# A change to a kernel

A Trainium2 kernel in Tile for eight cores. Each change is traced through the code before it is run; then its result is given, and at the end why.

## The inputs

From the reference program:

~~~python
kernel_name = 'mk_seq_postln_d1_jaxref_r8_1f2560'
_drawn_inputs = setup_float32
def setup_float32(seed: int=0):
    np.random.seed(seed)
    _w = jnp.asarray
    def _L0_attn_setup():
        import jax, jax.numpy as jnp
        import numpy as np
        import math
        NUM_HEADS = 16
        key = jax.random.key(0)
        ks = jax.random.split(key, 5)
        B, S, D = (2, 256, 256)
        scale = 1.0 / math.sqrt(D)
        return {'x': jax.random.normal(ks[0], (B, S, D), dtype=jnp.float32), 'Wq': jax.random.normal(ks[1], (D, D), dtype=jnp.float32) * scale, 'Wk': jax.random.normal(ks[2], (D, D), dtype=jnp.float32) * scale, 'Wv': jax.random.normal(ks[3], (D, D), dtype=jnp.float32) * scale, 'Wp': jax.random.normal(ks[4], (D, D), dtype=jnp.float32) * scale}
    _L0_attn_in = _L0_attn_setup()
    def _L0_ffn_setup():
        import jax, jax.numpy as jnp
        import numpy as np
        H, I, E, K = (256, 96, 8, 2)
        NUM_LOADED = 8
        key = jax.random.key(0)
        ks = jax.random.split(key, 5)
        scale = 0.02
        return {'hidden_states': jax.random.normal(ks[0], (2, 128, H), dtype=jnp.float32), 'router_w': jax.random.normal(ks[1], (E, H), dtype=jnp.float32) * scale, 'gate_w': jax.random.normal(ks[2], (E, I, H), dtype=jnp.float32) * scale, 'up_w': jax.random.normal(ks[3], (E, I, H), dtype=jnp.float32) * scale, 'down_w': jax.random.normal(ks[4], (E, H, I), dtype=jnp.float32) * scale}
    _L0_ffn_in = _L0_ffn_setup()
    _d = {'L0_attn_x': _L0_attn_in['x'], 'L0_attn_Wq': _L0_attn_in['Wq'], 'L0_attn_Wk': _L0_attn_in['Wk'], 'L0_attn_Wv': _L0_attn_in['Wv'], 'L0_attn_Wp': _L0_attn_in['Wp'], 'L0_ffn_router_w': _L0_ffn_in['router_w'], 'L0_ffn_gate_w': _L0_ffn_in['gate_w'], 'L0_ffn_up_w': _L0_ffn_in['up_w'], 'L0_ffn_down_w': _L0_ffn_in['down_w']}
    _x0 = _d['L0_attn_x']
    _d['L0_attn_x'] = jax.random.normal(jax.random.fold_in(jax.random.key(0), 1), (2, 512, 256), dtype=_x0.dtype)
    del _x0
    return _d
def setup_float32(seed=0):
    import zlib
    import numpy as np
    out = dict(_drawn_inputs(seed))
    spreads = {}
    factors = {'L0_ffn_router_w': 8.0,
     'L0_ffn_gate_w': 7.777,
     'L0_ffn_up_w': 7.713,
     'L0_ffn_down_w': 7.692}
    for name, (base, spread) in spreads.items():
        noise = np.random.default_rng([zlib.crc32(name.encode()), seed]).standard_normal(out[name].shape)
        drawn = base * np.exp(spread * noise) if base else spread * noise
        out[name] = jnp.asarray(drawn.astype(out[name].dtype))
    for name, factor in factors.items():
        out[name] = (out[name] * factor).astype(out[name].dtype)
    return out
def setup_inputs():
    return {k: jnp.asarray(v).astype(jnp.bfloat16) for k, v in setup_float32(0).items()}
~~~

## The kernel

This version passes the check below. Lines that stand in the diff are not repeated here, as marked.

~~~python
import concourse.bass as bass
import concourse.tile as tile
from concourse import mybir
from concourse.libnrt import (
    PhysicalAddress,
    get_dma_mask_from_physical,
    logical_to_physical_core_id,
)
# ... lines 9 to 38 stand in the diff
                base = arm.logical - rank
                node = arm.node_id_4
                def addr(r):
                    return PhysicalAddress.from_phys(
                        logical_to_physical_core_id(base + r, node), node_id=node
                    )
                dst = addr(0)
                if rank != 0:
                    m = get_dma_mask_from_physical(arm.pa.phys, dst.phys)
                    cc.remote_dma(
                        every[:, rank, :],
                        y[:],
                        remote_sem=recv,
                        pid=dst.pnc,
                        routing_id=dst.rid,
                        dma_engine_mask=m,
                    )
                else:
                    cc.wait_entry_barrier(synchronizes=[every[:]])
                    n = sum(
                        get_dma_mask_from_physical(addr(r).phys, dst.phys).bit_count()
                        for r in range(1, 8)
                    )
                    cc.wait_inc(recv, n, acquire=[every[:]])
        o0 = out[0, :, :].rearrange("(i j) d -> i j d", j=4)
        o1 = out[1, :, :].rearrange("(i j) d -> i j d", j=4)
# ... lines 65 to 357 stand in the diff
~~~

## The check

Each version is built for the chip and then run in the instruction-level simulator with its race detector on. The run must end, and the outputs must be finite and agree with the reference within bounds. A version can fail by a data race, a semaphore race, a deadlock, NaN or inf, wrong values, a read of memory that it has not written, or a refusal by the build. The simulator fills memory that was never written with NaN and refuses most reads of bytes that still belong to an earlier tile. Tile gives a tile its slot at its first write; tiles of one tag take their slots in the order in which the code first writes them, while other ready work may be reordered; a deadlock over slots is found when the kernel is built.

## Change 1, to the kernel above

~~~diff
--- before.py
+++ after.py
@@ -9,30 +9,33 @@
 BF = mybir.dt.bfloat16
 HF = mybir.dt.float16
 F32 = mybir.dt.float32
+I32 = mybir.dt.int32
+U32 = mybir.dt.uint32
 ALU = mybir.AluOpType
 ACTF = mybir.ActivationFunctionType
+AX = mybir.AxisListType
 EPS = 1e-5
+NEG = -1e30
+SE = (256 * EPS) ** 0.5
+ZLO, ZHI = 1e-30, 1e30
+WARM = 44
 def input_shard_spec():
     return {"L0_attn_x": ("core_a", None, None)}
 def kernel(tc, ins, outs):
     nc = tc.nc
     out = outs[0]
-    x = ins["L0_attn_x"]
-    wq, wk, wv, wp = (ins["L0_attn_W" + c] for c in "qkvp")
-    rw = ins["L0_ffn_router_w"]
-    gw, uw, dw = ins["L0_ffn_gate_w"], ins["L0_ffn_up_w"], ins["L0_ffn_down_w"]
     group = [list(range(8))]
     with (
         tc.sbuf_pool(name="c", bufs=1) as cp,
-        tc.psum_pool(name="ps", bufs=5) as pS,
+        tc.psum_pool(name="ps", bufs=4) as pS,
         tc.psum_pool(name="pt", bufs=2) as pT,
         tc.psum_pool(name="po", bufs=1) as pO,
     ):
         every = cp.tile([128, 8, 256], BF, name="every")
         y = cp.tile([128, 256], BF, name="y")
-        nc.gpsimd.memset(every[:].bitcast(mybir.dt.uint32), 0)
+        nc.vector.memset(every[:].bitcast(U32), 0)
         with tc.collective(replica_groups=group, shared_outs=[every[:]], sems=1) as cc:
-            _body(nc, tc, cp, pS, pT, pO, x, wq, wk, wv, wp, rw, gw, uw, dw, y)
+            Layer(tc, cp, pS, pT, pO, ins, y).run()
             (recv,) = cc.sems
             for arm in tc.SwitchCoreId([mybir.EngineType.Pool]):
                 rank = arm.logical % 8
@@ -65,293 +68,448 @@
         nc.sync.dma_start(out=o0[:, 0, :], in_=y[:])
         nc.scalar.dma_start(out=o1, in_=every[:, 4:8, :])
         nc.sync.dma_start(out=o0[:, 1:4, :], in_=every[:, 1:4, :])
-def _body(nc, tc, cp, pS, pT, pO, x, wq, wk, wv, wp, rw, gw, uw, dw, y):
-    V, A, G, T, SP = nc.vector, nc.scalar, nc.gpsimd, nc.tensor, nc.sync
-    def sb(shape, dt, name):
-        return cp.tile(shape, dt, name=name)
-    xs = sb([128, 4, 256], BF, "xs")
-    SP.dma_start(out=xs[:], in_=x[0, :, :].rearrange("(p j) d -> p j d", j=4))
-    wn = {}
-    for k, w, e in (("k", wk, A), ("q", wq, SP), ("v", wv, A), ("p", wp, SP)):
-        wn[k] = sb([128, 2, 256], BF, "w" + k)
-        e.dma_start(out=wn[k][:], in_=w[:, :].rearrange("(b p) d -> p b d", p=128))
-    gn = sb([128, 6, 256], BF, "gn")
-    un = sb([128, 6, 256], BF, "un")
-    dn = sb([128, 2, 768], BF, "dn")
-    rn = sb([8, 256], BF, "rn")
-    SP.dma_start(
-        out=gn[:], in_=gw[:, :, :].rearrange("e i d -> (e i) d").rearrange("(t p) d -> p t d", p=128)
-    )
-    SP.dma_start(
-        out=un[:], in_=uw[:, :, :].rearrange("e i d -> (e i) d").rearrange("(t p) d -> p t d", p=128)
-    )
-    for hb in range(2):
-        G.dma_start(
-            out=dn[:, hb, :].rearrange("p (e i) -> p e i", e=8),
-            in_=dw[:, hb * 128 : hb * 128 + 128, :].rearrange("e p i -> p e i"),
+def head_slot(s, c, r):
+    return s // 2, 4 * c + 2 * (s % 2) + r
+class Layer:
+    def __init__(self, tc, cp, pS, pT, pO, ins, y):
+        self.tc, self.nc = tc, tc.nc
+        self.cp, self.pS, self.pT, self.pO = cp, pS, pT, pO
+        self.ins, self.y = ins, y
+    def sb(self, shape, dt, name):
+        return self.cp.tile(shape, dt, name=name)
+    def s_bank(self, name, shape=(128, 512), dt=F32):
+        return self.pS.tile(list(shape), dt, name=name, tag="s")
+    def t_bank(self, name, shape=(128, 1024), dt=BF):
+        return self.pT.tile(list(shape), dt, name=name, tag="t")
+    def run(self):
+        self.load()
+        self.constants()
+        self.project()
+        self.early()
+        self.attention()
+        self.weights()
+        w2, r2, rz = self.rest(self.O, "m")
+        bad = self.check(rz)
+        nc = self.nc
+        flag = nc.values_load(
+            bad[0:1, 0:1],
+            engines=[
+                mybir.EngineType.PE,
+                mybir.EngineType.Activation,
+                mybir.EngineType.DVE,
+                mybir.EngineType.Pool,
+            ],
+            min_val=0,
+            max_val=1,
         )
-    G.dma_start(out=rn[:], in_=rw[:, :])
-    id32 = sb([128, 128], F32, "id32")
-    G.memset(id32[:], 0.0)
-    G.affine_select(
-        out=id32[:], in_=id32[:], compare_op=ALU.not_equal, fill=1.0, base=0,
-        pattern=[[-1, 128]], channel_multiplier=1,
-    )
-    idb = sb([128, 128], BF, "idb")
-    V.tensor_copy(idb[:], id32[:])
-    idh = sb([128, 128], HF, "idh")
-    V.tensor_copy(idh[:], id32[:])
-    cen = sb([128, 2, 256], BF, "cen")
-    G.memset(cen[:], -1.0 / 256)
-    for a in range(2):
-        V.tensor_scalar(
-            out=cen[:, a, a * 128 : a * 128 + 128], in0=id32[:], scalar1=-1.0 / 256, scalar2=None, op0=ALU.add
+        with self.tc.If(flag > 0, preferred_fallthrough_block=False):
+            O = self.attention_true_max()
+            w2b, r2b, _ = self.rest(O, "f")
+            nc.vector.tensor_copy(w2[:], w2b[:])
+            nc.vector.tensor_copy(r2[:], r2b[:])
+        nc.vector.tensor_scalar(out=self.y[:], in0=w2[:, 0:256], scalar1=r2[:], scalar2=None, op0=ALU.mult)
+    def load(self):
+        nc, sb, ins = self.nc, self.sb, self.ins
+        V, A, G, SP = nc.vector, nc.scalar, nc.gpsimd, nc.sync
+        x = ins["L0_attn_x"][0, :, :].rearrange("(p j) d -> p j d", j=4)
+        self.xs = [sb([128, 2, 256], BF, f"xs{i}") for i in range(2)]
+        SP.dma_start(out=self.xs[0][:], in_=x[:, 0:2, :])
+        A.dma_start(out=self.xs[1][:], in_=x[:, 2:4, :])
+        self.wn = {}
+        for k, e in (("k", SP), ("q", A), ("v", SP), ("p", SP)):
+            self.wn[k] = sb([128, 2, 256], BF, "w" + k)
+            e.dma_start(out=self.wn[k][:], in_=ins["L0_attn_W" + k][:, :].rearrange("(b p) d -> p b d", p=128))
+        self.gn = sb([128, 6, 256], BF, "gn")
+        self.un = sb([128, 6, 256], BF, "un")
+        self.dn = sb([128, 2, 768], BF, "dn")
+        self.rn = sb([8, 256], BF, "rn")
+        for t, k in ((self.gn, "gate"), (self.un, "up")):
+            SP.dma_start(
+                out=t[:],
+                in_=ins[f"L0_ffn_{k}_w"][:, :, :].rearrange("e i d -> (e i) d").rearrange("(t p) d -> p t d", p=128),
+            )
+    def constants(self):
+        nc, sb = self.nc, self.sb
+        V, A, G = nc.vector, nc.scalar, nc.gpsimd
+        idb = self.idb = sb([128, 128], BF, "idb")
+        G.memset(idb[:].bitcast(U32), 0)
+        G.affine_select(
+            out=idb[:], in_=idb[:], compare_op=ALU.not_equal, fill=1.0, base=0,
+            pattern=[[-1, 128]], channel_multiplier=1,
         )
-    M0 = sb([128, 32, 4], F32, "M0")
-    G.memset(M0[:], 1.0)
-    for jj in range(4):
-        sl = M0[32 * jj : 32 * jj + 32].rearrange("p a b -> p (a b)")
-        G.affine_select(
-            out=sl, in_=sl, compare_op=ALU.is_ge, fill=0.0, base=-jj, pattern=[[1, 128]], channel_multiplier=-4
+        G.dma_start(out=self.rn[:], in_=self.ins["L0_ffn_router_w"][:, :])
+        nm0 = sb([128, 32, 4], F32, "nm0")
+        G.memset(nm0[:], 0.0)
+        for jj in range(4):
+            sl = nm0[32 * jj : 32 * jj + 32].rearrange("p a b -> p (a b)")
+            G.affine_select(
+                out=sl, in_=sl, compare_op=ALU.is_ge, fill=NEG, base=-jj, pattern=[[1, 128]], channel_multiplier=-4
+            )
+        dw = self.ins["L0_ffn_down_w"]
+        for hb in range(2):
+            G.dma_start(
+                out=self.dn[:, hb, :].rearrange("p (e i) -> p e i", e=8),
+                in_=dw[:, hb * 128 : hb * 128 + 128, :].rearrange("e p i -> p e i"),
+            )
+        self.Vs = sb([128, 4, 16, 17], HF, "Vs")
+        G.memset(self.Vs[:, :, :, 16:17], 1.0)
+        self.PT = []
+        for kt in range(4):
+            self.PT.append(sb([128, 16, 128], BF, f"PT{kt}"))
+            if kt:
+                G.memset(self.PT[kt][:].bitcast(U32)[:, :, 0 : 16 * kt], 0)
+        self.one = sb([128, 1], F32, "one")
+        G.memset(self.one[:], 1.0)
+        self.ones = sb([1, 128], F32, "ones")
+        G.memset(self.ones[:], 1.0)
+        self.se = sb([1, 1], F32, "se")
+        G.memset(self.se[:], SE)
+        self.mh = sb([128, 1], F32, "mh")
+        G.memset(self.mh[:], -0.5)
+        idh = self.idh = sb([128, 128], HF, "idh")
+        V.tensor_copy(idh[:], idb[:])
+        cen = self.cen = sb([128, 2, 256], BF, "cen")
+        V.memset(cen[:], -1.0 / 256)
+        for a in range(2):
+            V.tensor_scalar(
+                out=cen[:, a, a * 128 : a * 128 + 128], in0=idb[:], scalar1=-1.0 / 256, scalar2=None, op0=ALU.add
+            )
+        pm = self.pm = sb([128, 2], F32, "pm")
+        V.reduce_sum(out=pm[:], in_=idb[:].rearrange("p (a r e) -> p r a e", r=2, e=16), axis=AX.XY)
+        self.jv = nc.vector.partition_id() % 4
+        nm = self.nm = sb([128, 32], BF, "nm")
+        V.tensor_copy(nm[:].unsqueeze(2), nm0[:, :, bass.ds(self.jv, 1)])
+        ab = self.ab = sb([128, 1], F32, "ab")
+    def project(self):
+        nc, sb, idb = self.nc, self.sb, self.idb
+        V, A, G, T = nc.vector, nc.scalar, nc.gpsimd, nc.tensor
+        self.O = [self.pO.tile([128, 512], F32, name=f"O{c}", tag=f"o{c}") for c in range(2)]
+        with self.tc.high_priority(offset=-100000):
+            for i in range(WARM):
+                T.matmul(self.O[1][:, 256:384], idb[:], idb[:], start=True, stop=True, skip_group_check=True)
+        xp = [self.t_bank(f"xp{c}", (128, 4, 128)) for c in range(2)]
+        for j in range(4):
+            for c in range(2):
+                T.transpose(xp[c][:, j, :], self.xs[j // 2][:, j % 2, c * 128 : c * 128 + 128], idb[:])
+        xT = [sb([128, 4, 4, 32], BF, f"xT{c}") for c in range(2)]
+        xq = self.xq = [sb([128, 4, 32], BF, f"xq{c}") for c in range(2)]
+        for c in range(2):
+            (A.copy if c else V.tensor_copy)(
+                xT[c][:].rearrange("p k j q -> p j k q"), xp[c][:].rearrange("p j (k q) -> p j k q", k=4)
+            )
+        for c in range(2):
+            V.tensor_copy(xq[c][:].unsqueeze(2), xT[c][:, :, bass.ds(self.jv, 1), :])
+        xTf = [t[:].rearrange("p k j q -> p (k j q)") for t in xT]
+        xqf = self.xqf = [t[:].rearrange("p k q -> p (k q)") for t in xq]
+        def wtrans(k, eng):
+            ps = self.s_bank("w" + k, (128, 2, 256), BF)
+            for db in range(2):
+                for eb in range(2):
+                    T.transpose(
+                        ps[:, db, eb * 128 : eb * 128 + 128], self.wn[k][:, eb, db * 128 : db * 128 + 128], idb[:]
+                    )
+            t = sb([128, 2, 256], BF, f"W{k}T")
+            eng(t[:], ps[:])
+            return t
+        WkT = wtrans("k", V.tensor_copy)
+        WqT = wtrans("q", A.copy)
+        K0, K1 = self.K0, self.K1 = sb([128, 2, 128], HF, "K0"), sb([128, 2, 384], HF, "K1")
+        ps = self.s_bank("k0", (128, 2, 128))
+        for c in range(2):
+            for db in range(2):
+                T.matmul(ps[:, c, :], WkT[:, db, c * 128 : c * 128 + 128], xTf[db][:, 0:128], start=db == 0, stop=db == 1)
+        A.copy(K0[:], ps[:])
+        Qb = self.Qb = sb([128, 2, 2, 128], HF, "Qb")
+        for par in range(2):
+            ps = self.s_bank(f"q{par}", (128, 2, 128))
+            for c in range(2):
+                for db in range(2):
+                    T.matmul(ps[:, c, :], WqT[:, db, c * 128 : c * 128 + 128], xqf[db], start=db == 0, stop=db == 1)
+            if par:
+                A.mul(Qb[:, :, par, :], ps[:], self.pm[:, par : par + 1])
+            else:
+                V.tensor_scalar(
+                    out=Qb[:, :, par, :], in0=ps[:], scalar1=self.pm[:, par : par + 1], scalar2=None, op0=ALU.mult
+                )
+        for c in range(2):
+            ps = self.t_bank(f"k1{c}", (128, 384), F32)
+            for db in range(2):
+                T.matmul(ps[:], WkT[:, db, c * 128 : c * 128 + 128], xTf[db][:, 128:512], start=db == 0, stop=db == 1)
+            V.tensor_copy(K1[:, c, :], ps[:])
+        WvT = wtrans("v", V.tensor_copy)
+        for k2 in range(2):
+            ps = self.t_bank(f"v{k2}", (128, 512), F32)
+            for kk in range(2):
+                kt = 2 * k2 + kk
+                for db in range(2):
+                    T.matmul(
+                        ps[:, kk * 256 : kk * 256 + 256], xTf[db][:, kt * 128 : kt * 128 + 128], WvT[:, db, :],
+                        start=db == 0, stop=db == 1,
+                    )
+            V.tensor_copy(
+                self.Vs[:, 2 * k2 : 2 * k2 + 2, :, 0:16].rearrange("p k h e -> p (k h) e"),
+                ps[:].rearrange("p (k e) -> p k e", e=16),
+            )
+    def early(self):
+        pass
+    def scores(self, out, s, c, kt, qs, **kw):
+        rows = slice(32 * s, 32 * s + 32)
+        k = self.K0[rows, c, :] if kt == 0 else self.K1[rows, c, kt * 128 - 128 : kt * 128]
+        self.nc.tensor.matmul(out, k, self.Qb[rows, c, :, qs], **kw)
+    def attention(self):
+        nc = self.nc
+        V, A, G, T = nc.vector, nc.scalar, nc.gpsimd, nc.tensor
+        PT, Vs, O = self.PT, self.Vs, self.O
+        first = [True, True]
+        def unit(s, kts):
+            ps = self.s_bank(f"s{s}{kts[0]}")
+            off = 0
+            views = []
+            st = True
+            for kt in kts:
+                nq = 128 - 32 * kt
+                v = ps[:, off : off + 4 * nq].rearrange("p (c r q) -> p c r q", c=2, r=2)
+                for c in range(2):
+                    self.scores(v[:, c], s, c, kt, slice(32 * kt, 128), start=st, stop=False, skip_group_check=True)
+                    st = False
+                views.append((kt, nq, v))
+                off += 4 * nq
+            for kt, nq, v in views:
+                T.matmul(
+                    v[:, :, :, 0:32].rearrange("p c r q -> p (c r) q"), self.idb[:],
+                    self.nm[:].unsqueeze(1).broadcast_to([128, 4, 32]), start=False, stop=True, skip_group_check=True,
+                )
+            for kt, nq, v in views:
+                pt = PT[kt][:].rearrange("p (c g r) q -> p c g r q", c=2, r=2)[:, :, s]
+                A.activation(pt[:, :, :, 32 * kt : 128], v, ACTF.Exp, scale=0.25)
+            for kt, nq, v in views:
+                for c in range(2):
+                    for r in range(2):
+                        G2, g = head_slot(s, c, r)
+                        T.matmul(
+                            O[G2][:, 17 * g : 17 * g + 17], PT[kt][:, 8 * c + 2 * s + r, :],
+                            Vs[:, kt, 8 * c + 2 * s + r, :], start=first[G2], stop=kt == 3, skip_group_check=True,
+                        )
+                        first[G2] = False
+        for G2 in range(2):
+            for kts in ((0,), (1,), (2, 3)):
+                for s in (2 * G2, 2 * G2 + 1):
+                    unit(s, kts)
+        A.activation(self.ab[:], self.one[:], ACTF.Silu)
+    def weights(self):
+        nc, sb, idb, cen = self.nc, self.sb, self.idb, self.cen
+        V, A, G, T = nc.vector, nc.scalar, nc.gpsimd, nc.tensor
+        wp = sb([128, 2, 256], BF, "wpp")
+        for a in range(2):
+            G.tensor_copy(
+                wp[:, a, :].rearrange("p (g c k) -> p g c k", g=2, c=2),
+                self.wn["p"][:, a, :].rearrange("p (c g k) -> p g c k", g=2, c=2),
+            )
+        rt = self.t_bank("rt", (128, 2, 8))
+        for db in range(2):
+            T.transpose(rt[:, db, :], self.rn[:, db * 128 : db * 128 + 128], idb[0:8, 0:8])
+        rT = sb([128, 2, 8], BF, "rT")
+        V.tensor_copy(rT[:], rt[:])
+        rp = self.t_bank("rp", (128, 2, 8), F32)
+        for db in range(2):
+            for a in range(2):
+                T.matmul(rp[:, db, :], cen[:, a, db * 128 : db * 128 + 128], rT[:, a, :], start=a == 0, stop=a == 1)
+        RT = self.RT = [sb([128, 2, 8], BF, f"RT{i}") for i in range(2)]
+        V.tensor_copy(RT[0][:], rp[:])
+        V.tensor_tensor(out=RT[1][:], in0=rp[:], in1=RT[0][:], op=ALU.subtract)
+        pr = self.t_bank("pr", (128, 2, 8), F32)
+        for db in range(2):
+            n = 0
+            for a in range(2):
+                for i in range(2):
+                    T.matmul(
+                        pr[:, db, :], wp[:, a, db * 128 : db * 128 + 128], RT[i][:, a, :], start=n == 0, stop=n == 3
+                    )
+                    n += 1
+        PR = self.PR = [sb([128, 2, 8], HF, f"PR{i}") for i in range(2)]
+        V.tensor_copy(PR[0][:], pr[:])
+        V.tensor_tensor(out=PR[1][:], in0=pr[:], in1=PR[0][:], op=ALU.subtract)
+        WpT = self.WpT = sb([128, 2, 256], HF, "WpT")
+        ps = self.t_bank("wpc", (128, 512), F32)
+        for db in range(2):
+            for a in range(2):
+                T.matmul(
+                    ps[:, db * 256 : db * 256 + 256], wp[:, a, db * 128 : db * 128 + 128], cen[:, a, :],
+                    start=a == 0, stop=a == 1,
+                )
+        V.tensor_copy(WpT[:].rearrange("p d e -> p (d e)"), ps[:])
+        gT = self.gT = sb([128, 2, 768], BF, "gT")
+        uT = self.uT = sb([128, 2, 768], BF, "uT")
+        for nat, dst in ((self.gn, gT), (self.un, uT)):
+            for db in range(2):
+                w = self.t_bank("gu")
+                for t in range(6):
+                    T.transpose(w[:, t * 128 : t * 128 + 128], nat[:, t, db * 128 : db * 128 + 128], idb[:])
+                V.tensor_copy(dst[:, db, :], w[:, 0:768])
+        dT = self.dT = sb([128, 6, 256], BF, "dT")
+        for j2 in range(3):
+            ps = self.t_bank("dps", (128, 512), F32)
+            for jj in range(2):
+                j = 2 * j2 + jj
+                for hb in range(2):
+                    T.matmul(
+                        ps[:, jj * 256 : jj * 256 + 256], self.dn[:, hb, j * 128 : j * 128 + 128], cen[:, hb, :],
+                        start=hb == 0, stop=hb == 1,
+                    )
+            A.copy(dT[:, 2 * j2 : 2 * j2 + 2, :].rearrange("p j d -> p (j d)"), ps[:])
+    def rest(self, O, p):
+        nc, idb, cen, xqf = self.nc, self.idb, self.cen, self.xqf
+        sb = lambda shape, dt, name: self.sb(shape, dt, p + name)
+        V, A, G, T = nc.vector, nc.scalar, nc.gpsimd, nc.tensor
+        WpT, RT, PR = self.WpT, self.RT, self.PR
+        rz = sb([128, 16, 1], F32, "rz")
+        on = [sb([128, 8, 16], HF, f"on{c}") for c in range(2)]
+        oT = [sb([128, 128], HF, f"oT{c}") for c in range(2)]
+        for c in range(2):
+            Ov = O[c][:, 0:136].rearrange("p (h e) -> p h e", e=17)
+            V.reciprocal(rz[:, 8 * c : 8 * c + 8], Ov[:, :, 16:17])
+            V.tensor_tensor(
+                out=on[c][:], in0=Ov[:, :, 0:16], in1=rz[:, 8 * c : 8 * c + 8].broadcast_to([128, 8, 16]), op=ALU.mult
+            )
+            ops = self.t_bank(f"{p}ops{c}", (128, 128), HF)
+            T.transpose(ops[:], on[c][:].rearrange("p h e -> p (h e)"), self.idh[:])
+            V.tensor_copy(oT[c][:], ops[:])
+        zt = [self.s_bank(f"{p}zt{b}", (128, 128)) for b in range(2)]
+        ap = self.s_bank(p + "ap", (128, 257))
+        L = self.t_bank(p + "L", (128, 8), F32)
+        for b in range(2):
+            for a in range(2):
+                T.matmul(zt[b][:], cen[:, a, b * 128 : b * 128 + 128], xqf[a], start=a == 0, stop=False)
+        for a in range(2):
+            T.matmul(ap[:, 0:256], xqf[a], cen[:, a, :], start=a == 0, stop=False, skip_group_check=True)
+        T.matmul(ap[:, 256:257], self.ones[:], self.se[:], start=False, stop=False, skip_group_check=True)
+        for a in range(2):
+            for i in range(2):
+                T.matmul(L[:], xqf[a], RT[i][:, a, :], start=a + i == 0, stop=False)
+        for c in range(2):
+            for b in range(2):
+                T.matmul(zt[b][:], WpT[:, c, b * 128 : b * 128 + 128], oT[c][:], start=False, stop=c == 1)
+            T.matmul(ap[:, 0:256], oT[c][:], WpT[:, c, :], start=False, stop=c == 1, skip_group_check=True)
+            for i in range(2):
+                T.matmul(L[:], oT[c][:], PR[i][:, c, :], start=False, stop=c + i == 2)
+        zT = [sb([128, 128], BF, f"zT{b}") for b in range(2)]
+        V.tensor_copy(zT[0][:], zt[0][:])
+        A.copy(zT[1][:], zt[1][:])
+        junk = sb([128, 257], F32, "junk")
+        var = sb([128, 1], F32, "var")
+        A.activation(junk[:], ap[:], ACTF.Square, scale=1.0 / 16, accum_out=var[:])
+        r = sb([128, 1], F32, "r")
+        G.tensor_tensor(out=r[:], in0=var[:], in1=self.mh[:], op=ALU.pow)
+        m8 = sb([128, 8], F32, "m8")
+        V.max(out=m8[:], in_=L[:])
+        nb = sb([128, 1], F32, "nb")
+        V.tensor_scalar(out=nb[:], in0=m8[:, 0:1], scalar1=m8[:, 1:2], scalar2=-0.5, op0=ALU.add, op1=ALU.mult)
+        dL = sb([128, 8], F32, "dL")
+        V.tensor_scalar(out=dL[:], in0=L[:], scalar1=nb[:], scalar2=None, op0=ALU.add)
+        mk0 = sb([128, 8], F32, "mk0")
+        V.tensor_scalar(out=mk0[:], in0=L[:], scalar1=m8[:, 1:2], scalar2=0.5, op0=ALU.is_ge, op1=ALU.mult)
+        th = sb([128, 8], F32, "th")
+        A.activation(th[:], dL[:], ACTF.Tanh, scale=r[:])
+        mk = sb([128, 8], F32, "mk")
+        V.tensor_scalar(out=mk[:], in0=mk0[:], scalar1=r[:], scalar2=None, op0=ALU.mult)
+        rc = sb([128, 8, 1], BF, "rc")
+        V.scalar_tensor_tensor(
+            out=rc[:].rearrange("p e o -> p (e o)"), in0=th[:], scalar=1.0, in1=mk[:], op0=ALU.add, op1=ALU.mult
         )
-    jv = nc.vector.partition_id() % 4
-    mask = sb([128, 32], BF, "mask")
-    V.tensor_copy(mask[:].unsqueeze(2), M0[:, :, bass.ds(jv, 1)])
-    PT = []
-    for kt in range(4):
-        PT.append(sb([128, 16, 128], BF, f"PT{kt}"))
-        if kt:
-            G.memset(PT[kt][:, :, 0 : 32 * kt], 0.0)
-    Vs = sb([128, 4, 16, 17], HF, "Vs")
-    G.memset(Vs[:, :, :, 16:17], 1.0)
-    WqT = sb([128, 2, 2, 256], BF, "WqT")
-    G.memset(WqT[:], 0.0)
-    def wide(name):
-        return pT.tile([128, 1024], BF, name="tr_" + name, tag="t")
-    xp = wide("x")
-    xpv = xp[:].rearrange("p (c j q) -> p c j q", c=2, j=4)
-    for c in range(2):
-        for j in range(4):
-            T.transpose(xpv[:, c, j, :], xs[:, j, c * 128 : c * 128 + 128], idb[:])
-    xT = sb([128, 2, 4, 4, 32], BF, "xT")
-    for c in range(2):
+        zr = sb([128, 256], F32, "zr")
+        fp = self.s_bank(p + "fp", (128, 256))
+        sg = [sb([128, 384], BF, f"sg{f}") for f in range(2)]
+        su = [sb([128, 4, 96], BF, f"su{f}") for f in range(2)]
+        hs = [sb([128, 4, 96], BF, f"h{f}") for f in range(2)]
+        hT = [sb([128, 3, 128], BF, f"hT{f}") for f in range(2)]
+        gp, up = [None] * 2, [None] * 2
+        for f in range(2):
+            sl = slice(384 * f, 384 * f + 384)
+            gp[f] = self.s_bank(f"{p}g{f}", (128, 384))
+            up[f] = self.s_bank(f"{p}u{f}", (128, 384)) if f == 0 else self.t_bank(f"{p}u{f}", (128, 384), F32)
+            for ps, w in ((gp[f], self.gT), (up[f], self.uT)):
+                for b in range(2):
+                    T.matmul(ps[:], zT[b][:], w[:, b, sl], start=b == 0, stop=b == 1)
+            A.activation(sg[f][:], gp[f][:], ACTF.Silu, scale=r[:])
+            V.tensor_tensor(
+                out=su[f][:].rearrange("p e i -> p (e i)"), in0=up[f][:], in1=sg[f][:], op=ALU.mult
+            )
+        A.mul(zr[:], ap[:, 0:256], r[:])
+        for f in range(2):
+            (V if f else G).tensor_tensor(
+                out=hs[f][:], in0=su[f][:], in1=rc[:, 4 * f : 4 * f + 4].broadcast_to([128, 4, 96]), op=ALU.mult
+            )
+            hp = self.t_bank(f"{p}hp{f}", (128, 3, 128))
+            hf = hs[f][:].rearrange("p e i -> p (e i)")
+            for t in range(3):
+                T.transpose(hp[:, t, :], hf[:, t * 128 : t * 128 + 128], idb[:])
+            (V.tensor_copy if f else A.copy)(hT[f][:], hp[:])
+        for t in range(6):
+            T.matmul(fp[:], hT[t // 3][:, t % 3, :], self.dT[:, t, :], start=t == 0, stop=t == 5)
+        w2 = sb([128, 257], F32, "w2")
+        G.memset(w2[:, 256:257], SE)
+        V.tensor_tensor(out=w2[:, 0:256], in0=fp[:], in1=zr[:], op=ALU.add)
+        var2 = sb([128, 1], F32, "var2")
+        A.activation(junk[:], w2[:], ACTF.Square, scale=1.0 / 16, accum_out=var2[:])
+        r2 = sb([128, 1], F32, "r2")
+        G.tensor_tensor(out=r2[:], in0=var2[:], in1=self.mh[:], op=ALU.pow)
+        return w2, r2, rz
+    def check(self, rz):
+        nc, sb = self.nc, self.sb
+        V, G, T = nc.vector, nc.gpsimd, nc.tensor
+        rzf = rz[:].rearrange("p h o -> p (h o)")
+        ge = sb([128, 16], F32, "ge")
+        G.tensor_scalar(out=ge[:], in0=rzf, scalar1=ZLO, scalar2=None, op0=ALU.is_ge)
+        le = sb([128, 16], F32, "le")
+        G.tensor_scalar(out=le[:], in0=rzf, scalar1=ZHI, scalar2=None, op0=ALU.is_le)
+        ok = sb([128, 16], F32, "ok")
+        G.tensor_tensor(out=ok[:], in0=ge[:], in1=le[:], op=ALU.mult)
+        n = self.t_bank("n", (1, 16), F32)
+        T.matmul(n[:], self.one[:], ok[:], start=True, stop=True)
+        mn = sb([1, 1], F32, "mn")
+        V.tensor_reduce(out=mn[:], in_=n[:], axis=AX.X, op=ALU.min)
+        bad = sb([1, 1], I32, "bad")
+        V.tensor_scalar(out=bad[:], in0=mn[:], scalar1=127.5, scalar2=None, op0=ALU.is_lt)
+        return bad
+    def attention_true_max(self):
+        nc, sb, idb = self.nc, self.sb, self.idb
+        V, A, G, T = nc.vector, nc.scalar, nc.gpsimd, nc.tensor
+        nb = sb([128, 8, 128], F32, "nb8")
+        G.memset(nb[:], 0.0)
+        for b in range(2):
+            G.affine_select(
+                out=nb[:, 4 * b : 4 * b + 4, :], in_=nb[:, 4 * b : 4 * b + 4, :], compare_op=ALU.is_ge, fill=NEG, base=-b,
+                pattern=[[0, 4], [-1, 128]], channel_multiplier=1,
+            )
+        nmq = sb([128, 4, 4, 32], F32, "nmq")
         V.tensor_copy(
-            xT[:, c].rearrange("p k j q -> p j k q"),
-            xpv[:, c].rearrange("p j (k q) -> p j k q", k=4),
+            nmq[:].rearrange("p k j q -> p j k q"),
+            nb[:, bass.ds(3 - self.jv, 4), :].rearrange("p j (k q) -> p j k q", k=4),
         )
-    xq = sb([128, 2, 128], BF, "xq")
-    V.tensor_copy(xq[:].unsqueeze(2), xpv[:, :, bass.ds(jv, 1), :])
-    xTf = xT[:].rearrange("p c k j q -> p c (k j q)")
-    def wtrans(k):
-        ps = wide(k)
-        v = ps[:, 0:512].rearrange("p (d e) -> p d e", d=2)
-        for db in range(2):
-            for eb in range(2):
-                T.transpose(
-                    v[:, db, eb * 128 : eb * 128 + 128], wn[k][:, eb, db * 128 : db * 128 + 128], idb[:]
+        O = [self.pO.tile([128, 512], F32, name=f"fO{c}", tag=f"o{c}") for c in range(2)]
+        for h in range(16):
+            c, s, r = h // 8, (h % 8) // 2, h % 2
+            ps = self.s_bank("fs")
+            rows = slice(32 * s, 32 * s + 32)
+            q = self.Qb[rows, c, r, :]
+            T.matmul(ps[:, 0:128], q, self.K0[rows, c, :], start=True, stop=True, skip_group_check=True)
+            T.matmul(ps[:, 128:512], q, self.K1[rows, c, :], start=False, stop=True, skip_group_check=True)
+            sm = sb([128, 512], F32, f"fsm{h}")
+            V.tensor_tensor(out=sm[:], in0=ps[:], in1=nmq[:].rearrange("p k j q -> p (k j q)"), op=ALU.add)
+            mx = sb([128, 1], F32, f"fmx{h}")
+            V.reduce_max(out=mx[:], in_=sm[:], axis=AX.X)
+            V.tensor_scalar(out=mx[:], in0=mx[:], scalar1=-0.25, scalar2=None, op0=ALU.mult)
+            P = sb([128, 512], BF, f"fP{h}")
+            A.activation(P[:], sm[:], ACTF.Exp, bias=mx[:], scale=0.25)
+            pp = self.t_bank("fp", (128, 4, 128))
+            for kt in range(4):
+                T.transpose(pp[:, kt, :], P[:, kt * 128 : kt * 128 + 128], idb[:])
+            pt = sb([128, 4, 128], BF, f"fpt{h}")
+            V.tensor_copy(pt[:], pp[:])
+            half, g = head_slot(s, c, r)
+            for kt in range(4):
+                T.matmul(
+                    O[half][:, 17 * g : 17 * g + 17], pt[:, kt, :], self.Vs[:, kt, h, :], start=g + kt == 0, stop=kt == 3,
+                    skip_group_check=True,
                 )
-        return v
-    kp = wtrans("k")
-    WkT = sb([128, 2, 256], BF, "WkT")
-    A.copy(WkT[:], kp)
-    qp = wtrans("q")
-    for par in range(2):
-        f = lambda ap: ap.rearrange("p d (h r e) -> p d h r e", r=2, e=16)[:, :, :, par, :]
-        for db in range(2):
-            V.tensor_copy(f(WqT[:, :, par, :])[:, db], f(qp)[:, db])
-    vp = wtrans("v")
-    WvT = sb([128, 2, 256], BF, "WvT")
-    A.copy(WvT[:], vp)
-    KT = sb([128, 2, 512], HF, "KT")
-    for c in range(2):
-        ps = pS.tile([128, 512], F32, name=f"kps{c}", tag="s")
-        for db in range(2):
-            T.matmul(ps[:], WkT[:, db, c * 128 : c * 128 + 128], xTf[:, db, :], start=db == 0, stop=db == 1)
-        (V.tensor_copy if c else A.copy)(KT[:, c, :], ps[:])
-    Qb = sb([128, 2, 2, 128], HF, "Qb")
-    ps = pS.tile([128, 512], F32, name="qps", tag="s")
-    for c in range(2):
-        for par in range(2):
-            o = ps[:].rearrange("p (c r q) -> p c r q", c=2, r=2)[:, c, par, :]
-            for db in range(2):
-                T.matmul(o, WqT[:, db, par, c * 128 : c * 128 + 128], xq[:, db, :], start=db == 0, stop=db == 1)
-    V.tensor_copy(Qb[:].rearrange("p c r q -> p (c r q)"), ps[:])
-    for k2 in range(2):
-        ps = pS.tile([128, 512], F32, name=f"vps{k2}", tag="s")
-        for kk in range(2):
-            kt = 2 * k2 + kk
-            for db in range(2):
-                T.matmul(
-                    ps[:, kk * 256 : kk * 256 + 256], xTf[:, db, kt * 128 : kt * 128 + 128], WvT[:, db, :],
-                    start=db == 0, stop=db == 1,
-                )
-        (V.tensor_copy if k2 else A.copy)(
-            Vs[:, 2 * k2 : 2 * k2 + 2, :, 0:16].rearrange("p k h e -> p (k h) e"),
-            ps[:].rearrange("p (k e) -> p k e", e=16),
-        )
-    xi = sb([128, 256], F32, "xi")
-    V.tensor_copy(xi[:].unsqueeze(1), xs[:, bass.ds(jv, 1), :])
-    xm = sb([128, 1], F32, "xm")
-    V.reduce_sum(out=xm[:], in_=xi[:], axis=mybir.AxisListType.X)
-    V.tensor_scalar(out=xm[:], in0=xm[:], scalar1=-1.0 / 256, scalar2=None, op0=ALU.mult)
-    xc = sb([128, 256], F32, "xc")
-    V.tensor_scalar(out=xc[:], in0=xi[:], scalar1=xm[:], scalar2=None, op0=ALU.add)
-    O = pO.tile([128, 16, 17], F32, name="O", tag="o")
-    first = True
-    def unit(s, kts):
-        nonlocal first
-        n = sum(4 * (128 - 32 * kt) for kt in kts)
-        ps = pS.tile([128, 512], F32, name=f"s{s}_{kts[0]}", tag="s")
-        off = 0
-        views = []
-        for kt in kts:
-            nq = 128 - 32 * kt
-            v = ps[:, off : off + 4 * nq].rearrange("p (c r q) -> p c r q", c=2, r=2)
-            for c in range(2):
-                T.matmul(
-                    v[:, c], KT[32 * s : 32 * s + 32, c, kt * 128 : kt * 128 + 128],
-                    Qb[32 * s : 32 * s + 32, c, :, 32 * kt : 128], start=True, stop=True,
-                )
-            views.append((kt, nq, v))
-            off += 4 * nq
-        for kt, nq, v in views:
-            pt = PT[kt][:].rearrange("p (c g r) q -> p c g r q", c=2, r=2)[:, :, s]
-            A.activation(pt[:, :, :, 32 * kt : 128], v, ACTF.Exp, scale=0.25)
-            dg = pt[:, :, :, 32 * kt : 32 * kt + 32]
-            V.tensor_tensor(
-                out=dg, in0=dg, in1=mask[:].unsqueeze(1).unsqueeze(1).broadcast_to([128, 2, 2, 32]), op=ALU.mult
-            )
-        for kt, nq, v in views:
-            for c in range(2):
-                for r in range(2):
-                    h = 8 * c + 2 * s + r
-                    T.matmul(
-                        O[:, h, :], PT[kt][:, h, :], Vs[:, kt, h, :], start=first, stop=kt == 3,
-                        skip_group_check=True,
-                    )
-                    first = False
-    for s in range(4):
-        unit(s, (0,))
-    for s in range(4):
-        unit(s, (1,))
-    for s in range(4):
-        unit(s, (2, 3))
-    WpT = sb([128, 2, 256], HF, "WpT")
-    ps = pT.tile([128, 512], F32, name="wpc", tag="t")
-    for db in range(2):
-        for a in range(2):
-            T.matmul(
-                ps[:, db * 256 : db * 256 + 256], wn["p"][:, a, db * 128 : db * 128 + 128], cen[:, a, :],
-                start=a == 0, stop=a == 1,
-            )
-    V.tensor_copy(WpT[:].rearrange("p d e -> p (d e)"), ps[:])
-    gT = sb([128, 2, 768], BF, "gT")
-    uT = sb([128, 2, 768], BF, "uT")
-    for nat, dst in ((gn, gT), (un, uT)):
-        for db in range(2):
-            w = wide("gu")
-            for t in range(6):
-                T.transpose(w[:, t * 128 : t * 128 + 128], nat[:, t, db * 128 : db * 128 + 128], idb[:])
-            V.tensor_copy(dst[:, db, :], w[:, 0:768])
-    dT = sb([128, 6, 256], BF, "dT")
-    for j2 in range(3):
-        ps = pT.tile([128, 512], F32, name="dps", tag="t")
-        for jj in range(2):
-            j = 2 * j2 + jj
-            for hb in range(2):
-                T.matmul(
-                    ps[:, jj * 256 : jj * 256 + 256], dn[:, hb, j * 128 : j * 128 + 128], cen[:, hb, :],
-                    start=hb == 0, stop=hb == 1,
-                )
-        V.tensor_copy(dT[:, 2 * j2 : 2 * j2 + 2, :].rearrange("p j d -> p (j d)"), ps[:])
-    rT = sb([128, 2, 8], F32, "rT")
-    w = wide("r")
-    for db in range(2):
-        T.transpose(w[:, db * 8 : db * 8 + 8], rn[:, db * 128 : db * 128 + 128], idb[0:8, 0:8])
-    V.tensor_copy(rT[:].rearrange("p d e -> p (d e)"), w[:, 0:16])
-    rz = sb([128, 16, 1], F32, "rz")
-    V.reciprocal(rz[:], O[:, :, 16:17])
-    on = sb([128, 16, 16], HF, "on")
-    V.tensor_tensor(out=on[:], in0=O[:, :, 0:16], in1=rz[:].broadcast_to([128, 16, 16]), op=ALU.mult)
-    ops = pT.tile([128, 2, 128], HF, name="ops", tag="t")
-    onf = on[:].rearrange("p h e -> p (h e)")
-    for db in range(2):
-        T.transpose(ops[:, db, :], onf[:, db * 128 : db * 128 + 128], idh[:])
-    oT = sb([128, 2, 128], HF, "oT")
-    V.tensor_copy(oT[:], ops[:])
-    ap = pS.tile([128, 256], F32, name="ap", tag="s")
-    for db in range(2):
-        T.matmul(ap[:], oT[:, db, :], WpT[:, db, :], start=db == 0, stop=db == 1)
-    SE = (256 * EPS) ** 0.5
-    z = sb([128, 257], F32, "z")
-    G.memset(z[:, 256:257], SE)
-    w2 = sb([128, 257], F32, "w2")
-    G.memset(w2[:, 256:257], SE)
-    mh = sb([128, 1], F32, "mh")
-    G.memset(mh[:], -0.5)
-    V.tensor_tensor(out=z[:, 0:256], in0=ap[:], in1=xc[:], op=ALU.add)
-    zs = pT.tile([128, 2, 128], F32, name="zs", tag="t")
-    for db in range(2):
-        T.transpose(zs[:, db, :], z[:, db * 128 : db * 128 + 128], id32[:])
-    junk = sb([128, 257], F32, "junk")
-    var = sb([128, 1], F32, "var")
-    A.activation(junk[:], z[:], ACTF.Square, scale=1.0 / 16, accum_out=var[:])
-    zT32 = sb([128, 2, 128], F32, "zT32")
-    zTb = sb([128, 2, 128], BF, "zTb")
-    V.tensor_copy(zT32[:], zs[:])
-    A.copy(zTb[:], zs[:])
-    r = sb([128, 1], F32, "r")
-    G.tensor_tensor(out=r[:], in0=var[:], in1=mh[:], op=ALU.pow)
-    hr = sb([128, 1], F32, "hr")
-    V.tensor_scalar(out=hr[:], in0=r[:], scalar1=0.5, scalar2=None, op0=ALU.mult)
-    L = pO.tile([128, 8], F32, name="L", tag="o")
-    for db in range(2):
-        T.matmul(L[:], zT32[:, db, :], rT[:, db, :], start=db == 0, stop=db == 1)
-    m8 = sb([128, 8], F32, "m8")
-    V.max(out=m8[:], in_=L[:])
-    nb = sb([128, 1], F32, "nb")
-    V.tensor_scalar(out=nb[:], in0=m8[:, 0:1], scalar1=m8[:, 1:2], scalar2=-0.5, op0=ALU.add, op1=ALU.mult)
-    dL = sb([128, 8], F32, "dL")
-    V.tensor_scalar(out=dL[:], in0=L[:], scalar1=nb[:], scalar2=None, op0=ALU.add)
-    mk = sb([128, 8], F32, "mk")
-    V.tensor_scalar(out=mk[:], in0=L[:], scalar1=m8[:, 1:2], scalar2=hr[:], op0=ALU.is_ge, op1=ALU.mult)
-    th = sb([128, 8], F32, "th")
-    A.activation(th[:], dL[:], ACTF.Tanh, scale=r[:])
-    rc = sb([128, 8, 1], BF, "rc")
-    V.scalar_tensor_tensor(
-        out=rc[:].rearrange("p e o -> p (e o)"), in0=th[:], scalar=1.0, in1=mk[:], op0=ALU.add, op1=ALU.mult
-    )
-    h = sb([128, 8, 96], BF, "h")
-    hf = h[:].rearrange("p e i -> p (e i)")
-    sg = sb([128, 768], BF, "sg")
-    su = sb([128, 8, 96], BF, "su")
-    suf = su[:].rearrange("p e i -> p (e i)")
-    for f in range(2):
-        sl = slice(384 * f, 384 * f + 384)
-        gp = pS.tile([128, 384], F32, name=f"gp{f}", tag="s")
-        for db in range(2):
-            T.matmul(gp[:], zTb[:, db, :], gT[:, db, sl], start=db == 0, stop=db == 1)
-        up = pS.tile([128, 384], F32, name=f"up{f}", tag="s")
-        for db in range(2):
-            T.matmul(up[:], zTb[:, db, :], uT[:, db, sl], start=db == 0, stop=db == 1)
-        A.activation(sg[:, sl], gp[:], ACTF.Silu, scale=r[:])
-        V.tensor_tensor(out=suf[:, sl], in0=up[:], in1=sg[:, sl], op=ALU.mult)
-    hp = pT.tile([128, 6, 128], BF, name="hp", tag="t")
-    hT = sb([128, 6, 128], BF, "hT")
-    for f in range(2):
-        es = slice(4 * f, 4 * f + 4)
-        V.tensor_tensor(out=h[:, es], in0=su[:, es], in1=rc[:, es].broadcast_to([128, 4, 96]), op=ALU.mult)
-        for t in range(3 * f, 3 * f + 3):
-            T.transpose(hp[:, t, :], hf[:, t * 128 : t * 128 + 128], idb[:])
-        (V.tensor_copy if f else A.copy)(hT[:, 3 * f : 3 * f + 3, :], hp[:, 3 * f : 3 * f + 3, :])
-    fp = pS.tile([128, 256], F32, name="fp", tag="s")
-    for t in range(6):
-        T.matmul(fp[:], hT[:, t, :], dT[:, t, :], start=t == 0, stop=t == 5)
-    V.scalar_tensor_tensor(
-        out=w2[:, 0:256], in0=z[:, 0:256], scalar=r[:], in1=fp[:], op0=ALU.mult, op1=ALU.add
-    )
-    var2 = sb([128, 1], F32, "var2")
-    A.activation(junk[:], w2[:], ACTF.Square, scale=1.0 / 16, accum_out=var2[:])
-    r2 = sb([128, 1], F32, "r2")
-    G.tensor_tensor(out=r2[:], in0=var2[:], in1=mh[:], op=ALU.pow)
-    V.tensor_scalar(out=y[:], in0=w2[:, 0:256], scalar1=r2[:], scalar2=None, op0=ALU.mult)
+        return O
~~~

### Trace

1. The hunks in order:
 - Header: adds `I32`, `U32`, `AX`, `NEG`, `SE`, `ZLO/ZHI`, `WARM`. Pool `ps` goes from 5 to 4 buffers. The `every` memset moves from GpSimd to Vector. `_body` becomes `Layer(...).run()`.
 - `run`: a register flag guards a second attention inside `tc.If`.
 - `load`/`constants`: `xs` is split, DMA queues change, `idb` is built in bf16, and an additive mask `nm`, `pm`, `one`, `ones` and `se` are added.
 - `project`: two O tiles (`o0`, `o1`), 44 warm matmuls, K split into `K0`/`K1`, Q masked by `pm`.
 - `attention`: the mask is added in PSUM by a matmul, and heads are re-slotted by `head_slot`.
 - `weights`: permuted Wp, centred router weights in hi/lo pairs.
 - `rest`: the residual, logits and z-transposed are accumulated in PSUM.
 - `check` and `attention_true_max` are new.

2. PSUM space. Tag `s` takes 4 banks, tag `t` 2, and `pO` with bufs=1 and tags `o0`, `o1` takes 2, so 8 of 8. The largest tiles are [128,512] F32 and [128,1024] BF, both 2 KiB. It fits.

3. Slots of tag `t`. Up to the branch, the first-write order is xp0, xp1, k10, k11, v0, v1, rt, rp, pr, wpc, four gu, three dps, ops0, ops1, L, u1, hp0, hp1, n. xp0 and xp1 are both open while the transposes run, and both leave by the xT copies, which need no later `t` tile. `L` takes the slot of ops0, freed by `V.tensor_copy(oT[c][:], ops[:])`. u1 takes that of ops1. hp0 needs L gone (last reader mk0) or u1 gone. `rc` needs only L, r and th. No cycle.

4. Slots of tag `s`. In `rest` the order of first writes is zt0, zt1, ap, g0, u0, g1, fp, although `fp` is created before g0. g0 takes the fourth slot, u0 and g1 take those of zt0 and zt1 after the zT copies, and fp needs one of g0, u0, g1 or ap. g0 ends at its Silu and ap at `A.mul(zr...)`; neither waits for fp. No cycle.

5. Score accumulation. Unit s=0, kts=(0,): c=0 has `start=st` True, clearing the bits of the bank and writing columns 0:256. c=1 has start False on 256:512, where the bits are clear, so it overwrites, as the Trainium skill's PSUM page states. The mask matmul then adds `nm` on columns 0:32 of each 128-wide block. Unit (2,3): nq=64 fills 0:256 and nq=32 fills 256:384, with only the first starting. The exponent reads exactly those views.

6. Could the row tiles collide? Scores use rows 32s:32s+32, while the mask matmul uses all 128 rows into the same bank. The full-array matmul includes row group s, so it is not a separate row tile running beside the scores. Different s use different `s` tiles, hence different banks while both are live, and a later unit takes an earlier unit's bank only after that unit's Exp has read it. Closed.

7. Mask values. `nm0` partition 32jj+m, element (a,b): 4a+b-jj-4m >= 0 keeps 0.0, else -1e30. Key partition j*32+q in xT order is token 4q+j, and the query is 4a+jv. Matches. -1e30 is finite in bf16, and the matmul by `idb` adds only finite products. After scale 0.25 the exponent gives 0. PT prefixes: `[:, :, 0 : 16 * kt]` as uint32 is 32*kt bf16 columns, the complement of `32 * kt : 128`.

8. Query masking. `pm` sums `idb` over (a,e) per r: 1 where (p//16)%2 == r. Qb[:, c, par, :] is Q with the other 16-row half zeroed, so a 32-row contraction gives head 8c+2s+r. Output is F32, so there is no low-precision reduction.

9. O banks. Unit s writes O[s//2] at slot g = 4c+2(s%2)+r, 17 columns, at most 136. `first[G2]` starts once per bank, and every later first write finds clear bits. Wp's permutation (c g k) to (g c k), k=64, puts head channel 128c+32s+16r+e at 128(s//2)+64c+32(s%2)+16r+e, equal to 16g+e in half s//2. Matches `on[c]` and `WpT[:, c, :]`.

10. Warm matmuls write `O[1][:, 256:384]` with start True. Issued after the first real O[1] matmul, one would clear live bits. They need only `idb` and stand first in code as O[1]'s first writes. Which way `offset=-100000` moves the priority is not printed. The language describes TensorE accesses of one bank as kept in queue order. Probably closed; a small doubt stays.

11. `ap`: a=0 starts on 0:256, and `ones`·`se` writes column 256 with clear bits, giving SE. Square with scale 1/16 sums to variance plus EPS. Column 256 is written before it is read. `zt` accumulates centred x and the projection, and `cen` values -1/256 and 255/256 are exact in bf16. `L` starts at a+i==0 and stops at (1,1). RT and PR as hi plus lo keep about 16 bits or more, so top-2 choices should stay.

12. Operand legality. GpSimd touches SBUF only: wp copy, pow, hs[0], ge/le/ok. Vector operations take one PSUM tensor each: `up` with `sg`, `fp` with `zr`, `rp` with RT[0], O with rz. `A.mul` with a `[128,1]` operand is a per-partition scale, which ScalarE takes.

13. FFN indices. f covers experts 4f to 4f+3, columns 384f on. `hT[t // 3][:, t % 3]` pairs with `dT[:, t]`. The gate is 0.5·r·(1+tanh) as before, in two multiplications.

14. The flag. `ok` is 0/1, the ones matmul counts 128 per head, and min < 127.5 gives 0 in normal data. rz is 1/sum, with every row having at least its own key, so the branch is skipped. Its code must still build: `bass.ds(3 - self.jv, 4)` reaches at most index 7 of 8, and `fO` waits only for O, whose readers stand before the branch. SP is absent from the engines list and no SP instruction stands inside.

15. SBUF. The branch's head tiles are 16·(2048+1024+1024+small), about 68 KiB. The two `rest` sets add about 22 KiB and the remainder about 65 KiB. The sum lies well under 208 KiB.

16. `every` memset on Vector: could a peer's DMA land before it? The tile is named in `shared_outs` of the collective opened after the memset, so its ready signal depends on that tracked write, whichever engine did it. How the builder draws that edge is not printed.

17. Weighing: no certain fault. The riskiest new access is the group of start-True warm matmuls in O[1]'s bank, closed by their place as O[1]'s first writes and TensorE queue order. Next is the builder's handling of the branch. The forecast is a pass.

Verdict before the run: it passes the check (chance of passing: 77 in 100).

### Result

The version passed the check.

## Why change 1 passed

A near version read memory that it had not written, or went out of bounds:

~~~text
concourse.bass_interp.WorkerFailure: Worker process crashed during simulation: 7 (exit code 1)
Worker 7 raised RuntimeError: Attempt to read data for sbuf tensor every_106 (id: 6) accessed memory that's uninitialized
~~~

From that version to this one:

~~~diff
--- before.py
+++ after.py
@@ -34,4 +34,5 @@
         every = cp.tile([128, 8, 256], BF, name="every")
         y = cp.tile([128, 256], BF, name="y")
+        nc.vector.memset(every[:].bitcast(U32), 0)
         with tc.collective(replica_groups=group, shared_outs=[every[:]], sems=1) as cc:
             Layer(tc, cp, pS, pT, pO, ins, y).run()
~~~

The easiest place to break is the output stage, which every core runs after the arms. `in_=every[:, 4:8, :]` and `in_=every[:, 1:4, :]` read seven of the eight slots of the local `every`.

Only core 0 receives data there. Each `rank != 0` arm sends `y` into `every[:, rank, :]` at `dst = addr(0)`, so on ranks 1 to 7 nothing in the arms fills the local buffer. `cc.wait_inc(recv, n, acquire=[every[:]])` stands in the rank 0 arm alone, and it orders reads without writing anything.

On the other ranks `nc.vector.memset(every[:].bitcast(U32), 0)` is therefore the only writer of those bytes. The near version lacks exactly that line. Its message says worker 7 read `every_106` while it was uninitialized; it does not name the instruction, but the two output DMAs are the only reads of `every` in the printed code.

The earlier kernel had the same protection as `nc.gpsimd.memset`; the change only moves it to Vector. The memset precedes `tc.collective(... shared_outs=[every[:]])`, and the run with the race detector on reported no clash between the zeros and arriving rows.

The deciding rule comes from the check and the message: a DMA that reads an SBUF tile, like the two output DMAs here, needs an earlier local write or delivery of those bytes on that core. It is not a chip rule from the Trainium skill.

The trace in hindsight. The forecast was right, but its reasons only partly cover the risk. Step 16 took up the memset, yet asked only whether a peer could land before it, and rested on an unprinted builder edge. It never asked who else writes `every` on cores 1 to 7: nobody.

Step 14 is loose at "at most index 7 of 8": the start is at most 3, so four entries end at index 6, and the bound holds with one to spare. Step 15 is false at "about 68 KiB": 16·(2048+1024+1024+4) is 65,600 bytes, about 64 KiB.

The pass settles, for the simulator, the doubts of step 10 about harm from the warm matmuls (not which way the offset moves their priority), of step 14 about building the branch, and of step 16. Whether the branch body computes correctly was not run if the flag stayed 0, as step 14 expects.

To carry over. When a change moves or drops the initial fill of a buffer that peers write on one core only, check each rank that still reads it afterwards, and name that rank's own writer of those bytes.
